# A change to a kernel

A Trainium2 kernel in raw Bass. Each change is traced through the code before it is run; then its result is given, and at the end why.

## The inputs

From the reference program:

~~~python
kernel_name = 'mk_flamingo_gated_d1_seqx_r4_4b00b1'
~~~

The reference program's inputs, by name, type and shape:

~~~text
x: float32 [8, 256, 512]
fside_S2_0: float32 [256]
ctx_2048: float32 [8, 256, 512]
g_xattn: float32 [1]
g_ffn: float32 [1]
L0_xattn_k: float32 [32, 512]
L0_ffn_router_w: float32 [512, 8]
L0_ffn_gate_w: float32 [8, 512, 1024]
L0_ffn_up_w: float32 [8, 512, 1024]
L0_ffn_down_w: float32 [8, 1024, 512]
~~~

## The kernel

This version passes the check below. Parts that the changes do not touch are left out, as marked.

~~~python
import concourse.bass as bass
from concourse import mybir
from contextlib import ExitStack
def flamingo_layer_kernel(
    nc: bass.Bass,
    x_rows: bass.AP,
    x_back: bass.AP,
    ctx_cols: bass.AP,
    ctx_back: bass.AP,
    skip: bass.AP,
    g_xattn: bass.AP,
    g_ffn: bass.AP,
    k: bass.AP,
    router_w: bass.AP,
    gate_w: bass.AP,
    up_w: bass.AP,
    down_w: bass.AP,
    out: bass.AP,
):
    f32 = mybir.dt.float32
    f32r = mybir.dt.float32r
    i32 = mybir.dt.int32
    bf16 = mybir.dt.bfloat16
    ALU = mybir.AluOpType
    ACT = mybir.ActivationFunctionType
    AX = mybir.AxisListType.X
    P = 128
    G, _, L = x_rows.shape
    H = k.shape[0]
    J = 8
    NB = P // (2 * J)
    LB = L // P
    COL = NB * J * J
    E, _, I = gate_w.shape
    IB = I // P
    TILES = G + E + 1
    G1 = G - 2
    SPARE = 2
    GS = G - 6
    SPACE = G1 + E + SPARE * E
    FILL = 3
    EPS = 1e-5
    ROWS = G * P
    NOBODY = 2 * ROWS
    KPAD = P + L
    ROW = L + 16
    CH = 4
    CW = LB * I // CH
    MW = CH * CW
    kparts = nc.dram_tensor("kparts", [H, 2, KPAD], f32)
    x2_dram = nc.dram_tensor("x2_dram", [G, P, L], f32)
    sorted_x = nc.dram_tensor("sorted_x", [FILL * (G - 2) * P, ROW], f32)
# ... lines 53 to 55 left out
    def put(name, shape, dt=f32, at=None):
        size = 2 if dt == bf16 else 4
        for n in shape[1:]:
            size *= n
        size = (size + 31) // 32 * 32
        if at is None:
            at = place
        t = nc.alloc_sbuf_tensor_at(name, shape, dt, offset=at[0])
        at[0] += size
        return t
    LINE, WIDE = 512, 2048
# ... lines 67 to 94 left out
    mark_act = put("mark_act", [P, 1])
# ... lines 96 to 98 left out
    ve1 = put("ve1", [P, 1])
# ... lines 100 to 103 left out
    ve2 = put("ve2", [P, 1])
# ... lines 105 to 149 left out
    prod = [put(f"prod{u}", [P, J + 1, LB * P], f32, half[u]) for u in range(2)]
# ... lines 151 to 209 left out
    with ctx:
        def sem(name):
            return ctx.enter_context(nc.semaphore(name))
        psum = [ctx.enter_context(nc.psum_tensor(f"bank{n}", [P, 512], f32)) for n in range(4)]
        pairs = [ctx.enter_context(nc.psum_tensor(f"pair{n}", [P, 1024], f32)) for n in range(2)]
# ... lines 215 to 248 left out
        s_var1 = sem("s_var1")
# ... lines 250 to 266 left out
        s_add2 = sem("s_add2")
# ... lines 268 to 277 left out
        s_ln1 = sem("s_ln1")
# ... lines 279 to 290 left out
        def wait(eng, s, value):
            if isinstance(value, int) and value <= 0:
                return
            eng.wait_ge(s, value)
        def stages(eng, body):
            for g in range(4):
                body(g, g % 2, g // 2)
            with eng.Fori(2, G // 2 - 1) as pair:
                body(2 * pair, 0, pair)
                body(2 * pair + 1, 1, pair)
            body(G - 2, 0, G // 2 - 1)
            body(G - 1, 1, G // 2 - 1)
        def blk(g, size=1):
            if isinstance(g, int):
                return slice(g * size, (g + 1) * size)
            return bass.ds(g * size, size)
        def known(g, test):
            return test(g) if isinstance(g, int) else True
        s_ready = [sem(f"s_ready_{n}") for n in ("gate", "up", "down")]
        def weight_chunk(kind, e, c):
            if kind < 2:
                w = gate_w if kind == 0 else up_w
                return w[blk(e), c * P:(c + 1) * P, :].rearrange("o p n -> (o p) n")
            rows = down_w[blk(e), 2 * c * P:(2 * c + 2) * P, :]
            return rows.rearrange("o (k p) n -> p (o k) n", p=P)
        def raw_chunk(kind, c):
            return raw[:, c, :] if kind < 2 else raw[:, c, :].rearrange("p (k n) -> p k n", k=2)
        GATE, UP, DOWN = range(3)
        ROUTE_STEPS = (4, 20, 24, 28, 41)
        def step(dve, n, instruction):
            instruction.then_inc(s_route, 1)
            dve.wait_ge(s_route, n)
        def pick_experts(dve, part, a, b):
            n = 0 if part == 0 else ROUTE_STEPS[1]
            V = nc.vector
# ... lines 326 to 335 left out
        def count_first(pe):
            pe.wait_ge(s_kv, 2 * G)
            pe.wait_ge(s_hot, 1)
            nc.tensor.matmul(v_bank[:, 0:(G1 + 1) * E], upper_b[:, :],
                             hot[:, 0:G1 + 1, :].rearrange("p g e -> p (g e)"), start=True, stop=False)
            for g in range(G1):
                nc.tensor.matmul(v_bank[:, (g + 1) * E:(G1 + 1) * E], ones_b[:, :],
                                        hot[:, g, :].unsqueeze(1).broadcast_to([P, G1 - g, E]),
                                        start=False, stop=False)
            for g in range(GS):
                last = nc.tensor.matmul(taken_bank, ones_b[:, :], hot[:, g, :], start=False, stop=(g == GS - 1))
            last.then_inc(s_cnt, 1)
        def count_last(pe):
            pe.wait_ge(s_hot, 2)
            nc.tensor.matmul(psum[2][:, 0:3 * E], upper_b[:, :],
                             hot[:, G1:G + 1, :].rearrange("p g e -> p (g e)"), start=True, stop=False)
            for g in range(2):
                last = nc.tensor.matmul(psum[2][:, (g + 1) * E:3 * E], ones_b[:, :],
                                        hot[:, G1 + g, :].unsqueeze(1).broadcast_to([P, 2 - g, E]),
                                        start=False, stop=(g == 1))
            last.then_inc(s_cnt, 1)
        def places_first(dve):
            n = ROUTE_STEPS[0]
            V = nc.vector
# ... lines 360 to 382 left out
        def choose(dve, groups):
            for g in groups:
                nc.vector.tensor_scalar(chosen[:, g, :], count_up[:, :], pos_f[:, g:g + 1], None, ALU.is_equal)\
                    .then_inc(s_choice, 1)
        def places_last(dve):
            n = ROUTE_STEPS[2]
            V = nc.vector
# ... lines 390 to 400 left out
        def tile_table(dve):
            n = ROUTE_STEPS[3]
            V = nc.vector
# ... lines 404 to 428 left out
        def scatter(eng, groups):
            for g in groups:
                nc.gpsimd.indirect_dma_start(
                    out=sorted_x[:, :], out_offset=bass.IndirectOffsetOnAxis(ap=pos[:, g:g + 1], axis=0),
                    in_=xn_rows[:, g * (L + 1):g * (L + 1) + ROW], in_offset=None).then_inc(s_scat, 16)
        def load_matrix(eng, kind, e, before=None, q_before=0):
            for c in range(CH):
                if before is not None:
                    eng.wait_ge(s_ready[before], q_before * CH + (c + 1))
                eng.dma_start(raw_chunk(kind, c), weight_chunk(kind, e, c)).then_inc(s_wraw[c], 16)
        def slot_parts(kind, slot, c):
            if kind == 2:
                return down_hi[:, c * CW:(c + 1) * CW], down_lo[:, c * CW:(c + 1) * CW]
            w = gate if kind == 0 else up
            o = slot * 2 * MW + c * CW
            return w[:, o:o + CW], w[:, o + MW:o + MW + CW]
        def first_raw(kind, c):
            return raw[:, c, :] if kind == GATE else up_raw[c][:, :]
        def first_high_parts(act, kind, chunks):
            for c in chunks:
                act.wait_ge(s_wraw[c] if kind == GATE else s_wup[c], 16)
                nc.scalar.activation(slot_parts(kind, 0, c)[0], first_raw(kind, c), ACT.Copy).then_inc(s_whi, 1)
        def first_low_parts(dve, kind, chunks):
            for c in chunks:
                hi, lo = slot_parts(kind, 0, c)
                dve.wait_ge(s_whi, kind * CH + c + 1)
                nc.vector.tensor_tensor(lo, first_raw(kind, c), hi.bitcast(f32), ALU.subtract)\
                    .then_inc(s_ready[kind], 1)
        gate_bank = pairs[0]
# ... lines 458 to 490 left out
        FIRST = 5
        def tiles(eng, body):
            eng.wait_ge(s_tab, 1)
            prior = eng.value_load(n_used[0:1, 0:1], min_val=G - 2, max_val=TILES - 2)
            last = eng.value_load(n_used[0:1, 1:2], min_val=G - 1, max_val=TILES - 1)
            body(0)
            with eng.Fori(1, TILES - 1) as t:
                with eng.If(t < last):
                    body(t)
            return last, prior
        def half_of(t, n):
            return t[:, n * (LB // 2):(n + 1) * (LB // 2), :].rearrange("p b t -> p (b t)")
        def flat(t):
            return t[:, :, :].rearrange("p b t -> p (b t)")
        with nc.Block() as block:
            @block.sync
            def _(eng):
                def rows(dram, g):
                    return dram[blk(g), :, :].rearrange("o p n -> (o p) n")
                def load_x(g, u, n):
                    wait(eng, s_xn, g - 1)
                    eng.dma_start(x_in[:, u, :], rows(x_back, g)).then_inc(s_x[u], 16)
                def load_cK(g, u):
                    wait(eng, s_kv, 2 * (g - 1))
                    eng.dma_start(cK[:, u, :], rows(ctx_back, g)).then_inc(s_cK[u], 16)
                def load_cT(g, u):
                    wait(eng, s_p, (g - 1) * 2 * LB)
                    wait(eng, s_skp, g - 1)
                    eng.dma_start(cT[:, u, :], rows(ctx_cols, g)).then_inc(s_c[u], 16)
                def load_t(g, u):
                    wait(eng, s_y, g * 2 * LB - 2 * LB)
                    back = bass.AP(kparts, 4 * g * KPAD + 1, [[1, P], [KPAD, 4], [1, L]])
                    eng.dma_start(strip[u][:, :, :].bitcast(f32), back).then_inc(s_t[u], 16)
                def load_t_first():
                    for hh, done in enumerate((s_tfirst, s_t[0])):
                        back = bass.AP(kparts, 2 * hh * KPAD + 1, [[1, P], [KPAD, 2], [1, L]])
                        eng.dma_start(strip[0][:, 2 * hh:2 * hh + 2, :].bitcast(f32), back).then_inc(done, 16)
                def store_x2(g, u):
                    eng.wait_ge(s_x2, g + 1)
                    eng.dma_start(rows(x2_dram, g), x_res[:, u, :]).then_inc(s_x2st[u], 16)
                def fill_rows(g):
                    eng.dma_start(sorted_x[blk(g - 1, FILL * P), :].rearrange("(k p) n -> p k n", p=P),
                                  fill[:, :].unsqueeze(1).broadcast_to([P, FILL, ROW])).then_inc(s_zfill, 16)
                def stage(g, u, n):
# ... lines 535 to 547 left out
                    if known(g, lambda g: 1 <= g < G - 1):
                        fill_rows(g)
                    if isinstance(g, int) and g == G - 1:
                        eng.wait_ge(s_khi, 2 * G)
                        eng.wait_ge(s_klo, 2 * G)
# ... lines 553 to 582 left out
                def load_three(q, before, q_before):
                    load_matrix(eng, GATE, q + 2, before, q_before)
                    load_matrix(eng, UP, q + 2, GATE, q + 2)
                    load_matrix(eng, DOWN, q + 1, UP, q + 2)
# ... lines 587 to 594 left out
            def _(eng):
# ... lines 596 to 613 left out
                for t, base0, stride in ((e_minus, 1 - E, 1), (bounds, 0, P), (iota_t, 0, 1)):
                    nc.gpsimd.iota(t[:, :], pattern=[[stride, t.shape[1]]], base=base0, channel_multiplier=0,
                                   allow_small_or_imprecise_dtypes=True).then_inc(s_const, 1)
                nc.gpsimd.iota(xn_all[:, :, L:L + 1], pattern=[[P, G]], base=0, channel_multiplier=1,
                               allow_small_or_imprecise_dtypes=True).then_inc(s_const, 1)
                nc.gpsimd.memset(hot[:, G1:G + 1, :], 0.0).then_inc(s_const, 1)
                nc.gpsimd.memset(xn_rows[:, G * (L + 1):], 0.0).then_inc(s_const, 1)
                eng.wait_ge(s_kpart, 1)
                nc.gpsimd.iota(count_up[:, :], pattern=[[1, P]], base=0, channel_multiplier=0,
                               allow_small_or_imprecise_dtypes=True).then_inc(s_count_up, 1)
                def skip_first(g, u, hh):
                    h = 2 * g + hh
                    eng.wait_ge(s_kv, h + 1)
                    wait(eng, s_skw, g - 1)
                    v = vc[:, u, :].rearrange("p (a r) -> p a r", r=2 * J)[:, :, hh * J:(hh + 1) * J]
                    same = kv[:, hh, :].rearrange("p (a d) -> p a d", d=J * J)[:, :, ::J + 1]
                    s_g = skip_b[:, blk(g, 2 * J)][:, hh * J:(hh + 1) * J]
                    nc.gpsimd.tensor_tensor(v, same, s_g.unsqueeze(1).broadcast_to([P, LB * NB, J]), ALU.mult)\
                        .then_inc(s_skip, 1)
                def kv_low(g, u, hh):
                    h = 2 * g + hh
                    eng.wait_ge(s_khi, h + 1)
                    if hh == 0:
                        wait(eng, s_add2, g - 2)
                    wait(eng, s_y, (h - 3) * LB)
                    nc.gpsimd.tensor_tensor(kv_lo[u][:, hh, :], kv[:, hh, :], kv_hi[u][:, hh, :].bitcast(f32),
                                            ALU.subtract).then_inc(s_klo, 1)
                def second_low():
                    some = slice(LB * COL // 2, LB * COL)
                    eng.wait_ge(s_khi, 2)
                    nc.gpsimd.tensor_tensor(kv_lo[0][:, 1, some], kv[:, 1, some],
                                            kv_hi[0][:, 1, some].bitcast(f32), ALU.subtract).then_inc(s_klo, 1)
                def skip_last(g, u, n):
                    eng.wait_ge(s_skc, g + 1)
                    eng.wait_ge(s_c[u], 16 * (n + 1))
                    wait(eng, s_att, g - 1)
                    nc.gpsimd.tensor_tensor(
                        prod[u][:, J, :].rearrange("p (a h j) -> p a h j", h=2, j=J),
                        cT[:, u, :].rearrange("p (a h j) -> p a h j", h=2, j=J),
                        skip_w[:, u, :, :].unsqueeze(3).broadcast_to([P, LB * NB, 2, J]), ALU.mult)\
                        .then_inc(s_skp, 1)
                def add_pairs(g, u):
                    eng.wait_ge(s_p, (g + 1) * 2 * LB)
                    nc.gpsimd.tensor_tensor(prod[u][:, 0:J // 2, :], prod[u][:, 0:J // 2, :],
                                            prod[u][:, J // 2:J, :], ALU.add).then_inc(s_add, 1)
                def add_half_pairs(g, u, hh):
                    eng.wait_ge(s_p, g * 2 * LB + (hh + 1) * LB)
                    terms = prod[u][:, 0:J, :].rearrange("p i (a r) -> p i a r", r=2 * J)[:, :, :, hh * J:(hh + 1) * J]
                    nc.gpsimd.tensor_tensor(terms[:, 0:J // 2], terms[:, 0:J // 2], terms[:, J // 2:J], ALU.add)\
                        .then_inc(s_add, 1)
                def before_conv(g, u):
                    for hh in range(2):
                        if isinstance(g, int) and g == 0 and hh == 0:
                            eng.wait_ge(s_small, 32)
                            eng.wait_ge(s_klo, 1)
                        skip_first(g, u, hh)
                        if isinstance(g, int) and g == 0:
                            if hh == 1:
                                second_low()
                        else:
                            kv_low(g, u, hh)
                        if isinstance(g, int) and g == 1 and hh == 0:
                            add_half_pairs(0, 0, 0)
                def stage(g, u, n):
                    if isinstance(g, int) and g == 1:
                        add_half_pairs(0, 0, 1)
                    elif known(g, lambda g: g >= 2):
                        add_pairs(g - 1, 1 - u)
                    if known(g, lambda g: g >= 1):
                        skip_last(g - 1, 1 - u, n - 1 + u)
                    if known(g, lambda g: g < G - 1):
                        before_conv(g + 1, 1 - u)
# ... lines 686 to 697 left out
                def after(place, *waits):
                    for s, value in waits:
                        wait(eng, s, value)
                    nc.gpsimd.tensor_tensor(mark_pool[:, place:place + 1], one, one, ALU.mult)
                def low_x(t):
                    eng.wait_ge(s_xT, t + 1)
                    if not isinstance(t, int):
                        nc.gpsimd.tensor_tensor(flat(xT_lo), xT_raw[:, :], flat(xT_hi).bitcast(f32),
                                                ALU.subtract).then_inc(s_xlo, 1)
                    wait(eng, s_held, t)
                    nc.gpsimd.tensor_tensor(id_next[:, :], xs[:, L:L + 1], one, ALU.mult).then_inc(s_next, 1)
                def out_rows(t):
                    eng.wait_ge(s_ys, t + 1)
                    eng.wait_ge(s_x2s, 16 * (t + 1))
                    nc.gpsimd.tensor_tensor(ys[:, :], ys[:, :], x2s[:, :], ALU.add).then_inc(s_yadd, 1)
                    after(1, (s_yadd, t + 1))
                    nc.gpsimd.indirect_dma_start(
                        out=out.rearrange("g p n -> (g p) n"),
                        out_offset=bass.IndirectOffsetOnAxis(ap=id_rows[:, 0:1], axis=0),
                        in_=ys[:, :], in_offset=None, bounds_check=ROWS - 1, oob_is_err=False).then_inc(s_out, 16)
                def tile(t):
                    eng.wait_ge(s_next, t + 1)
                    nc.gpsimd.tensor_tensor(id_held[:, :], id_next[:, :], one, ALU.mult).then_inc(s_held, 1)
                    if not isinstance(t, int):
                        eng.wait_ge(s_silu, t + 1)
                        eng.wait_ge(s_upc, t + 1)
# ... lines 724 to 726 left out
                        out_rows(t - 1)
                    eng.wait_ge(s_hT, t + 1)
                    nc.gpsimd.tensor_tensor(flat(hT_lo), mid[:, :], flat(hT_hi).bitcast(f32), ALU.subtract)\
                        .then_inc(s_hlo, 1)
                    after(0, (s_held, t + 1), (s_out, 16 * t))
                    nc.gpsimd.tensor_copy(id_rows[:, :], id_held[:, :]).then_inc(s_ids, 1)
                    after(2, (s_ids, t + 1))
                    nc.gpsimd.indirect_dma_start(
                        out=x2s[:, :], out_offset=None, in_=x2_dram[:, :, :].rearrange("g p n -> (g p) n"),
                        in_offset=bass.IndirectOffsetOnAxis(ap=id_rows[:, 0:1], axis=0),
                        bounds_check=ROWS - 1, oob_is_err=False).then_inc(s_x2s, 16)
                eng.wait_ge(s_log, G)
                nc.gpsimd.memset(x2s[:, :], 0.0).then_inc(s_clean, 1)
                eng.wait_ge(s_clean, 1)
                for u in range(2):
                    eng.wait_ge(s_x2st[u], 16 * (G // 2))
                eng.wait_ge(s_id_first, 16)
                nc.gpsimd.tensor_tensor(id_next[:, :], id_first[:, 0:1], one, ALU.mult).then_inc(s_next, 1)
                last, prior = tiles(eng, tile)
                after(0, (s_next, last + 1), (s_ready[DOWN], E * CH))
                nc.gpsimd.tensor_copy(id_end[:, :], id_next[:, :]).then_inc(s_id_end, 1)
                nc.gpsimd.memset(x2s_end[:, :], 0.0).then_inc(s_id_end, 1)
                eng.wait_ge(s_id_end, 2)
                nc.gpsimd.indirect_dma_start(
                    out=x2s_end[:, :], out_offset=None, in_=x2_dram[:, :, :].rearrange("g p n -> (g p) n"),
                    in_offset=bass.IndirectOffsetOnAxis(ap=id_end[:, 0:1], axis=0),
                    bounds_check=ROWS - 1, oob_is_err=False).then_inc(s_x2s_end, 16)
                out_rows(prior)
                eng.wait_ge(s_ys_end, 1)
                nc.gpsimd.indirect_dma_start(
                    out=out.rearrange("g p n -> (g p) n"),
                    out_offset=bass.IndirectOffsetOnAxis(ap=id_end[:, 0:1], axis=0),
                    in_=ys_end[:, :], in_offset=None, bounds_check=ROWS - 1, oob_is_err=False).then_inc(s_out_end, 16)
                eng.wait_ge(s_out, 16 * last)
            @block.scalar
            def _(act):
                def root1(g):
                    act.wait_ge(s_var1, g + 1)
                    nc.scalar.activation(sd1[:, :], ve1[:, :], ACT.Sqrt).then_inc(s_sd1, 1)
                def norm(dst, src, rs, nb, done):
                    nc.scalar.activation(dst, src, ACT.Identity, bias=nb[:, 0:1], scale=rs[:, 0:1]).then_inc(done, 1)
                def norm1(g, u):
                    act.wait_ge(s_nb1, g + 1)
                    wait(act, s_vtr, g)
                    norm(xn[:, :], x_in[:, u, :], rs1, nb1, s_xn)
                def norm2(g, u):
                    act.wait_ge(s_nb2, g + 1)
                    wait(act, s_x2tr, g - 1)
                    wait(act, s_xnc, g - 1)
                    norm(xn2[:, u, :], x_res[:, u, :], rs2, nb2, s_xn2)
                def xn2_out(g, u):
                    act.wait_ge(s_xn2, g + 1)
                    nc.scalar.activation(xn_all[:, blk(g), 0:L].rearrange("p o n -> p (o n)"), xn2[:, u, :],
                                         ACT.Copy).then_inc(s_xnc, 1)
                def k_high():
                    act.wait_ge(s_kin, 16)
                    nc.scalar.activation(k_hi[:, :], k_raw[:, :], ACT.Copy).then_inc(s_khalf, 1)
                def kv_high(g, u, hh):
                    h = 2 * g + hh
                    act.wait_ge(s_kv, h + 1)
                    wait(act, s_y, (h - 3) * LB)
                    nc.scalar.activation(kv_hi[u][:, hh, :], kv[:, hh, :], ACT.Copy).then_inc(s_khi, 1)
                def logits_out(g):
                    act.wait_ge(s_log, g + 1)
                    if known(g, lambda g: g < G - 2):
                        act.wait_ge(s_skf, g + 3)
                    nc.scalar.activation(logits[:, blk(g), :].rearrange("p o e -> p (o e)"), log_bank, ACT.Copy)\
                        .then_inc(s_logc, 1)
                def skip_out(g, u):
                    act.wait_ge(s_skf, g + 1)
                    wait(act, s_skp, g - 1)
                    nc.scalar.activation(skip_w[:, u, :, :].rearrange("p a h -> p (a h)"), skip_bank, ACT.Copy)\
                        .then_inc(s_skc, 1)
                def root2(g):
                    act.wait_ge(s_var2, g + 1)
                    nc.scalar.activation(sd2[:, :], ve2[:, :], ACT.Sqrt).then_inc(s_sd2, 1)
                def xn2T_out(g):
                    act.wait_ge(s_x2tr, g + 1)
                    wait(act, s_log, g)
                    nc.scalar.activation(xn2T[:, :, :].rearrange("p b t -> p (b t)"), x2T_bank, ACT.Copy)\
                        .then_inc(s_xn2T, 1)
                def stage(g, u, n):
# ... lines 809 to 819 left out
                    if known(g, lambda g: g < G - 2):
                        root1(g + 2)
                        norm1(g + 2, u)
                    if isinstance(g, int) and g == G - 1:
                        act.wait_ge(s_y, (G - 1) * 2 * LB)
                        first_high_parts(act, GATE, range(2))
                    if before:
                        root2(g - 1)
                        norm2(g - 1, 1 - u)
                        xn2_out(g - 1, 1 - u)
                    if isinstance(g, int) and g == G - 1:
                        first_high_parts(act, GATE, range(2, CH))
                act.dma_start(skip_b[:, :], bass.AP(skip.tensor, 0, [[0, P], [1, G * 2 * J]])).then_inc(s_small, 16)
# ... lines 833 to 857 left out
                logits_out(G - 1)
                nc.scalar.activation(mark_act[:, :], ones[:, 0:1], ACT.Silu)
                for n, (turned, done) in enumerate(((s_xtr0, s_xT0), (s_xtr, s_xT))):
                    act.wait_ge(turned, 1)
                    nc.scalar.activation(half_of(xT_hi_first, n), picked[n][:, 0:L // 2], ACT.Copy)\
                        .then_inc(done, 1)
                def load(t):
                    if not isinstance(t, int) or t > 1:
                        act.wait_ge(s_next, t)
                    at = at_one[0:1, 0:1] if isinstance(t, int) and t == 1 else tile_at[0:1, blk(t)]
                    place = bass.ds(act.value_load(at, min_val=0,
                                                   max_val=(FILL * (G - 2) - 1) * P), P)
                    act.dma_start(xs[:, :], sorted_x[place, 0:L + 1]).then_inc(s_xs, 16)
                def x_parts(t):
                    act.wait_ge(s_xtr, t + 1)
                    nc.scalar.activation(flat(xT_hi), x_bank[:, :], ACT.Copy)
                    wait(act, s_xlo, t)
                    nc.scalar.activation(xT_raw[:, :], x_bank[:, :], ACT.Copy).then_inc(s_xT, 1)
                def out_tile(t):
                    act.wait_ge(s_down, t + 1)
                    wait(act, s_out, 16 * t)
                    nc.scalar.activation(ys[:, :], out_bank[:, :], ACT.Copy, scale=tanh_f[:, 0:1]).then_inc(s_ys, 1)
                def tile(t):
                    if not isinstance(t, int):
                        act.wait_ge(s_gate, t + 1)
                        nc.scalar.activation(hid[:, :], gate_bank[:, :], ACT.Silu).then_inc(s_silu, 1)
                    if isinstance(t, int):
                        act.wait_ge(s_xtr, 2)
                        nc.scalar.activation(flat(xT_hi), x_bank[:, :], ACT.Copy).then_inc(s_xT, 1)
                        act.wait_ge(s_hid, 1)
                        nc.scalar.activation(mark_act[:, :], ones[:, 0:1], ACT.Copy).then_inc(s_upc, 1)
                    else:
                        act.wait_ge(s_up, t + 1)
                        wait(act, s_hlo, t)
# ... lines 892 to 918 left out
                out_tile(prior)
            @block.vector
            def _(dve):
                def norm_first(src, mv, ve, done, steps, g):
                    nc.vector.bn_stats(stats[:, :], src).then_inc(steps, 1)
                    dve.wait_ge(steps, 3 * g + 1)
                    nc.vector.tensor_copy(mark_dve[:, :], stats[:, 0:1])
                    nc.vector.bn_aggr(mv[:, :], stats[:, :]).then_inc(steps, 1)
                    dve.wait_ge(steps, 3 * g + 2)
                    nc.vector.tensor_scalar(ve[:, :], mv[:, 1:2], EPS, None, ALU.add).then_inc(done, 1)
                def norm_last(mv, sd, rs, nb, s_sd, s_norm, done, steps, g):
                    dve.wait_ge(s_sd, g + 1)
                    wait(dve, s_norm, g)
                    nc.vector.reciprocal(rs[:, :], sd[:, :]).then_inc(steps, 1)
                    dve.wait_ge(steps, 3 * g + 3)
                    nc.vector.tensor_scalar(nb[:, :], mv[:, 0:1], rs[:, 0:1], -1.0, ALU.mult, ALU.mult)\
                        .then_inc(done, 1)
                def ln1(g, u, n):
                    dve.wait_ge(s_x[u], 16 * (n + 1))
                    norm_first(x_in[:, u, :], mv1, ve1, s_var1, s_ln1, g)
                    norm_last(mv1, sd1, rs1, nb1, s_sd1, s_xn, s_nb1, s_ln1, g)
                def k_low():
                    dve.wait_ge(s_khalf, 1)
                    nc.vector.tensor_tensor(k_lo[:, :], k_raw[:, :], k_hi[:, :].bitcast(f32), ALU.subtract)\
                        .then_inc(s_kpart, 1)
                def outer(g, u, n, hh):
# ... lines 945 to 949 left out
                    wait(dve, s_klo, h - 1)
                    if isinstance(g, int) and g == 1 and hh == 1:
                        dve.wait_ge(s_klo0, 2)
                    wait(dve, s_skip, h - 1)
                    v = v_bank.rearrange("p (a r) -> p a r", r=2 * J)[:, :, hh * J:(hh + 1) * J]
                    c = cK[:, u, :].rearrange("p (a r) -> p a r", r=2 * J)[:, :, hh * J:(hh + 1) * J]
                    nc.vector.tensor_tensor(
                        kv[:, hh, :].rearrange("p (a i j) -> p a i j", i=J, j=J),
                        v.unsqueeze(3).broadcast_to([P, LB * NB, J, J]),
                        c.unsqueeze(2).broadcast_to([P, LB * NB, J, J]), ALU.mult).then_inc(s_kv, 1)
                def first_outer(hh):
                    dve.wait_ge(s_vtr, 1)
                    dve.wait_ge(s_cK[0], 16)
                    a = LB * NB // 2
                    v = v_bank.rearrange("p (a r) -> p a r", r=2 * J)[:, :, hh * J:(hh + 1) * J]
                    c = cK[:, 0, :].rearrange("p (a r) -> p a r", r=2 * J)[:, :, hh * J:(hh + 1) * J]
                    both = kv[:, hh, :].rearrange("p (a i j) -> p a i j", i=J, j=J)
                    for n, done in enumerate((s_kv0, s_kv)):
                        some = slice(n * a, (n + 1) * a)
                        nc.vector.tensor_tensor(both[:, some], v[:, some].unsqueeze(3).broadcast_to([P, a, J, J]),
                                                c[:, some].unsqueeze(2).broadcast_to([P, a, J, J]), ALU.mult)\
                            .then_inc(done, 1)
                def first_low(hh, n, high, done):
                    some = slice(n * (LB * COL // 2), (n + 1) * (LB * COL // 2))
                    dve.wait_ge(high, hh + 1)
                    nc.vector.tensor_tensor(kv_lo[0][:, hh, some], kv[:, hh, some],
                                            kv_hi[0][:, hh, some].bitcast(f32), ALU.subtract).then_inc(done, 1)
                def product(g, u, n, hh, lb):
                    h = 2 * g + hh
                    if hh == 0 and lb == 0:
                        dve.wait_ge(s_c[u], 16 * (n + 1))
                        wait(dve, s_att, g - 1)
                    dve.wait_ge(s_y, h * LB + lb + 1)
                    c = cT[:, u, lb * P:(lb + 1) * P].rearrange("p (b r) -> p b r", r=2 * J)
                    c = c[:, :, hh * J:(hh + 1) * J].unsqueeze(3).broadcast_to([P, NB, J, J])
                    dst = prod[u][:, 0:J, lb * P:(lb + 1) * P].rearrange("p i (b r) -> p b i r", r=2 * J)
                    nc.vector.tensor_tensor(dst[:, :, :, hh * J:(hh + 1) * J],
                                            y_bank[lb][:, :].rearrange("p (b i j) -> p b i j", i=J, j=J),
                                            c, ALU.mult).then_inc(s_p, 1)
                def residual(g, u, n):
                    if isinstance(g, int) and g == 0:
                        dve.wait_ge(s_tanh, 2)
                    dve.wait_ge(s_att, g + 1)
                    dve.wait_ge(s_r[u], 16 * (n + 1))
                    nc.vector.scalar_tensor_tensor(out=x_res[:, u, :], in0=att_bank, scalar=tanh_x[:, 0:1],
                                                   in1=x_res[:, u, :], op0=ALU.mult, op1=ALU.add)\
                        .then_inc(s_x2, 1)
                def ln2_first(g, u):
                    dve.wait_ge(s_x2, g + 1)
                    norm_first(x_res[:, u, :], mv2, ve2, s_var2, s_ln2, g)
                def ln2_last(g):
                    norm_last(mv2, sd2, rs2, nb2, s_sd2, s_xn2, s_nb2, s_ln2, g)
                def add_last_pairs(g, u):
                    dve.wait_ge(s_add, G + 1)
                    dve.wait_ge(s_p, (g + 1) * 2 * LB)
                    terms = prod[u][:, 0:J, :].rearrange("p i (a r) -> p i a r", r=2 * J)[:, :, :, J:2 * J]
                    nc.vector.tensor_tensor(terms[:, 0:J // 2], terms[:, 0:J // 2], terms[:, J // 2:J], ALU.add)\
                        .then_inc(s_add, 1)
                def add_fours(g, u):
                    dve.wait_ge(s_add, G + 2 if isinstance(g, int) and g == G - 1 else g + 2)
                    nc.vector.tensor_tensor(prod[u][:, 0:2, :], prod[u][:, 0:2, :], prod[u][:, 2:4, :], ALU.add)\
                        .then_inc(s_add2, 1)
                def skip_sum(g, u):
                    dve.wait_ge(s_skip, 2 * (g + 1))
                    wait(dve, s_skf, g - 1)
                    nc.vector.tensor_reduce(skip_r[:, u, :, :],
                                            vc[:, u, :].rearrange("p (a h i) -> p a h i", h=2, i=J), AX, ALU.add)\
                        .then_inc(s_skw, 1)
                def stage(g, u, n):
                    more = known(g, lambda g: g < G - 1)
                    before = known(g, lambda g: g >= 1)
                    final = isinstance(g, int) and g == G - 1
                    first = isinstance(g, int) and g == 0
                    product(g, u, n, 0, 0)
                    if first:
                        outer(1, 1, 0, 0)
                    product(g, u, n, 0, 1)
                    skip_sum(g, u)
                    if more and not first:
                        outer(g + 1, 1 - u, n + u, 0)
                    product(g, u, n, 0, 2)
                    if known(g, lambda g: g >= 2):
                        add_fours(g - 1, 1 - u)
                    if more:
                        outer(g + 1, 1 - u, n + u, 1)
                    if final:
                        pick_experts(dve, 0, 0, G1)
                    product(g, u, n, 0, 3)
                    if known(g, lambda g: g < G - 2):
                        ln1(g + 2, u, n + 1)
                    second = isinstance(g, int) and g == 1
                    if second:
                        product(g, u, n, 1, 0)
                        product(g, u, n, 1, 1)
                    if before:
                        residual(g - 1, 1 - u, n - 1 + u)
                    if not second:
                        product(g, u, n, 1, 0)
                    if final:
                        places_first(dve)
                    if before:
# ... lines 1051 to 1080 left out
                for n, (high, done) in enumerate(((s_xT0, s_xlo0), (s_xT, s_xlo))):
                    dve.wait_ge(high, 1)
                    nc.vector.tensor_tensor(half_of(xT_lo_first, n), picked[n][:, 0:L // 2],
                                            half_of(xT_hi_first, n).bitcast(f32), ALU.subtract).then_inc(done, 1)
                places_last(dve)
                first_low_parts(dve, UP, range(CH))
                tile_table(dve)
                def split_matrix(kind, slot, count, chunks=range(CH)):
                    for c in chunks:
                        hi, lo = slot_parts(kind, slot, c)
                        dve.wait_ge(s_wraw[c], count * 16)
                        nc.vector.tensor_copy(hi, raw[:, c, :]).then_inc(s_whi, 1)
                        dve.wait_ge(s_whi, count * CH + (c + 1))
                        nc.vector.tensor_tensor(lo, raw[:, c, :], hi.bitcast(f32), ALU.subtract)\
                            .then_inc(s_ready[kind], 1)
                dve.wait_ge(s_att, G)
# ... lines 1097 to 1099 left out
                dve.wait_ge(s_up, 1)
                nc.vector.tensor_tensor(hid[:, :], hid[:, :], up_bank[:, :], ALU.mult).then_inc(s_hid, 1)
                dve.wait_ge(s_xT, 2)
                nc.vector.tensor_tensor(flat(xT_lo), x_bank[:, :], flat(xT_hi).bitcast(f32), ALU.subtract)\
                    .then_inc(s_xlo, 1)
                split_matrix(DOWN, 0, 2, range(1, CH))
# ... lines 1106 to 1126 left out
                dve.wait_ge(s_up, last + 1)
                nc.vector.tensor_tensor(hid[:, :], hid[:, :], up_bank[:, :], ALU.mult).then_inc(s_hid_end, 1)
                for n in range(2):
                    dve.wait_ge(s_hi_end, n + 1)
                    nc.vector.tensor_tensor(hT_lo_end[:, n * LB:(n + 1) * LB, :].rearrange("p b t -> p (b t)"),
                                            h_bank[n][:, :], hT_hi_end[:, n * LB:(n + 1) * LB, :]
                                            .rearrange("p b t -> p (b t)").bitcast(f32), ALU.subtract)\
                        .then_inc(s_lo_end, 1)
                dve.wait_ge(s_down_end, 1)
                dve.wait_ge(s_x2s_end, 16)
                nc.vector.scalar_tensor_tensor(out=ys_end[:, :], in0=x_bank[:, :], scalar=tanh_f[:, 0:1],
                                               in1=x2s_end[:, :], op0=ALU.mult, op1=ALU.add).then_inc(s_ys_end, 1)
            @block.tensor
            def _(pe):
                def transposes(bank, src, done):
                    for b in range(LB):
                        last = nc.tensor.transpose(bank[:, b * P:(b + 1) * P], src(slice(b * P, (b + 1) * P)),
                                                   ident[:, :])
                    last.then_inc(done, 1)
                def keep_busy(n):
                    for _ in range(n):
                        nc.tensor.transpose(y_bank[3][:, 0:P], ident[:, :], ident[:, :])
                def v_in(g):
                    pe.wait_ge(s_xn, g + 1)
                    wait(pe, s_kv, 2 * g)
                    transposes(v_bank, lambda cols: xn[:, cols], s_vtr)
                def conv(g, u, n, hh, blocks):
                    h = 2 * g + hh
                    for lb in blocks:
                        halves = isinstance(g, int) and g == 0
                        if lb == 0:
                            pe.wait_ge(s_klo0 if halves else s_klo, h + 1)
                            if halves and hh == 0:
                                pe.wait_ge(s_tfirst, 16)
                            elif hh == 0 or halves:
                                pe.wait_ge(s_t[u], 16 * (n + 1))
                        if halves and lb == LB // 2:
                            pe.wait_ge(s_klo, h + 1)
                        wait(pe, s_p, (h - 1) * LB + lb + 1)
                        for mb in range(lb + 1):
                            d = lb - mb
                            for n, (t, v) in enumerate(((0, kv_hi), (0, kv_lo), (1, kv_hi))):
                                last = nc.tensor.matmul(
                                    y_bank[lb][:, :], strip[u][:, 2 * hh + t, d * P:(d + 1) * P],
                                    v[u][:, hh, mb * COL:(mb + 1) * COL],
                                    start=(mb == 0 and n == 0), stop=(mb == lb and n == 2))
                        last.then_inc(s_y, 1)
                def logits_of(g):
                    pe.wait_ge(s_xn2T, g + 1)
                    wait(pe, s_logc, g)
                    pe.wait_ge(s_skc, min(g + 2, G) if isinstance(g, int) else g + 2)
                    for b in range(LB):
                        last = nc.tensor.matmul(log_bank, xn2T[:, b, :], router[:, b, :],
                                                start=(b == 0), stop=(b == LB - 1))
                    last.then_inc(s_log, 1)
                def skip_turn(g, u):
                    pe.wait_ge(s_skw, g + 1)
                    wait(pe, s_skc, g)
                    nc.tensor.matmul(skip_bank, flip[:, :], skip_r[:, u, :, :].rearrange("p a h -> p (a h)"),
                                     start=True, stop=True).then_inc(s_skf, 1)
                def sum_heads(g, u):
                    five = isinstance(g, int) and g in (0, G - 1)
                    if five:
                        pe.wait_ge(s_add, 2 if g == 0 else G + 2)
                    else:
                        pe.wait_ge(s_add2, g)
                    pe.wait_ge(s_skp, g + 1)
                    wait(pe, s_x2, g)
                    terms = [0, 1, 2, 3, J] if five else [0, 1, J]
                    for lb in range(LB):
                        for i in terms:
                            last = nc.tensor.matmul(att_bank[:, lb * P:(lb + 1) * P],
                                                    prod[u][:, i, lb * P:(lb + 1) * P], ident[:, :],
                                                    start=(i == 0), stop=(i == J), is_transpose=True)
                    last.then_inc(s_att, 1)
                def x2_in(g, u):
                    pe.wait_ge(s_xn2, g + 1)
                    wait(pe, s_xn2T, g)
                    transposes(x2T_bank, lambda cols: xn2[:, u, cols], s_x2tr)
                def stage(g, u, n):
                    before = known(g, lambda g: g >= 1)
                    conv(g, u, n, 0, (0, 1, 2))
                    if isinstance(g, int) and g == 0:
                        v_in(1)
                    if known(g, lambda g: g >= 2):
                        logits_of(g - 2)
                    first = isinstance(g, int) and g == 0
                    second = isinstance(g, int) and g == 1
                    if not first:
                        skip_turn(g, u)
                    conv(g, u, n, 0, (3,))
                    if first:
                        skip_turn(g, u)
                    if before and not second:
                        sum_heads(g - 1, 1 - u)
                    conv(g, u, n, 1, (0,))
                    if isinstance(g, int) and g == G - 1:
                        count_first(pe)
                    conv(g, u, n, 1, (1,))
                    if second:
                        sum_heads(0, 0)
                    conv(g, u, n, 1, (2, 3))
                    if known(g, lambda g: g < G - 2):
                        v_in(g + 2)
                    if before:
                        x2_in(g - 1, 1 - u)
                pe.wait_ge(s_const, 9)
                keep_busy(18)
                v_in(0)
                keep_busy(26)
                stages(pe, stage)
                def expert_of(t):
                    return pe.value_load(tile_q[0:1, blk(t)], min_val=0, max_val=E - 1)
                def x_in_array(t):
                    pe.wait_ge(s_xs, 16 * t)
                    wait(pe, s_xT, t)
                    for b in range(LB):
                        last = nc.tensor.transpose(x_bank[:, b * P:(b + 1) * P], xs[:, b * P:(b + 1) * P],
                                                   ident[:, :])
                    last.then_inc(s_xtr, 1)
                def take(groups, blocks=range(LB), done=None):
                    for g in groups:
                        pe.wait_ge(s_choice, g + 1)
                        for b in blocks:
                            n, c = divmod(b, LB // 2)
                            last = nc.tensor.matmul(picked[n][:, c * P:(c + 1) * P], xn_all[:, g, b * P:(b + 1) * P],
                                                    chosen[:, g, :], start=(g == 0 and c == 0),
                                                    stop=(g == GS - 1 and c == LB // 2 - 1))
                    if done is not None:
                        last.then_inc(done, 1)
# ... lines 1257 to 1270 left out
                def project(bank, weights, slot, done):
                    for half in range(I // 512):
                        last = project_half(bank, weights, slot, (xT_hi, xT_lo), half)
                    last.then_inc(done, 1)
                x_first = (xT_hi_first, xT_lo_first)
                def down_part(bank, hi, lo, blocks):
                    for b in blocks:
                        for n, (a, w) in enumerate(((hi, down_hi), (hi, down_lo), (lo, down_hi))):
                            last = nc.tensor.matmul(bank[:, :], a[:, b, :], w[:, b * 512:(b + 1) * 512],
                                                    start=(b == 0 and n == 0), stop=(b == IB - 1 and n == 2))
                    return last
                def down(t):
                    q = expert_of(t)
                    pe.wait_ge(s_hlo, t + 1)
                    wait(pe, s_ys, t)
                    for c in range(CH):
                        pe.wait_ge(s_ready[DOWN], q * CH + (c + 1))
                        last = down_part(out_bank, hT_hi, hT_lo, (2 * c, 2 * c + 1))
                    last.then_inc(s_down, 1)
                def turn_hid():
                    for b in range(IB):
                        last = nc.tensor.transpose(h_bank[b // LB][:, (b % LB) * P:(b % LB + 1) * P],
                                                   hid[:, b * P:(b + 1) * P], ident[:, :])
                    last.then_inc(s_htr, 1)
                def front_of_first():
                    pe.wait_ge(s_xlo0, 1)
                    pe.wait_ge(s_x2, G)
                    project_half(gate_bank, gate, 0, x_first, 0, GATE)
                    project_half(gate_bank, gate, 0, x_first, 1).then_inc(s_gate, 1)
                    pe.wait_ge(s_logc, G)
                    project_half(up_bank, up, 0, x_first, 0, UP)
                    project_half(up_bank, up, 0, x_first, 1).then_inc(s_up, 1)
                    x_in_array(1)
                def gate_of(t):
                    q = expert_of(t)
                    pe.wait_ge(s_xlo, t + 1)
                    pe.wait_ge(s_silu, t)
                    pe.wait_ge(s_ready[GATE], (q + 1) * CH)
                    project(gate_bank, gate, q % 2, s_gate)
                def tile(t):
                    if isinstance(t, int):
                        pe.wait_ge(s_hid, 1)
                        turn_hid()
# ... lines 1314 to 1359 left out
_NAMES = {
# ... lines 1361 to 1364 left out
def kernel(**inputs):
# ... lines 1366 to 1371 left out
    def by_group(a):
        a = np.asarray(a).reshape(nb, groups, 16, length).transpose(1, 0, 2, 3)
        return a.reshape(groups, nb * 16, length)
# ... lines 1375 to 1383 left out
    for name, a in arrays.items():
        arrays[name] = a = np.ascontiguousarray(a)
        args.append(nc.dram_tensor(name, a.shape, mb.dt.from_np(a.dtype), kind="ExternalInput").ap())
    args.append(nc.dram_tensor("out", arrays["x_rows"].shape, mb.dt.float32, kind="ExternalOutput").ap())
# ... lines 1388 to 1391 left out
~~~

## The check

Each version is built for the chip and then run in the instruction-level simulator with its race detector on. The run must end, and the outputs must be finite and agree with the reference within bounds. A version can fail by a data race, a semaphore race, a deadlock, NaN or inf, wrong values, a read of memory that it has not written, or a refusal by the build. The simulator fills memory that was never written with NaN and refuses most reads of bytes that still belong to an earlier tile. The race detector takes semaphore waits and drains, with what follows from them, as order. Queue order serves between TensorE's matmuls and transposes, except in the row-tile case below; on another engine it does not order a compute instruction's write after an earlier compute instruction's read, whatever the distance. It also counts as data races, when nothing orders them, two engines on one PSUM bank and 32-partition quadrant, reads included; two matmuls from different row tiles of one tiling mode into one bank and quadrant; and two Pool instructions in which different Q7 cores both read or both write the same 16 partitions, the cores being counted from each operand's start partition. A wait on an engine's compute instruction covers its earlier compute instructions. Most reads of SBUF or PSUM bytes last written under another tensor's name are refused, padding included.

## Change 1, to the kernel above

~~~diff
--- before.py
+++ after.py
@@ -763,6 +763,8 @@
                 def root1(g):
                     act.wait_ge(s_var1, g + 1)
                     nc.scalar.activation(sd1[:, :], ve1[:, :], ACT.Sqrt).then_inc(s_sd1, 1)
+                    if isinstance(g, int) and g == 0:
+                        nc.scalar.activation(mark_act[:, :], ve1[:, :], ACT.Square, accum_out=ve2[:, :])
                 def norm(dst, src, rs, nb, done):
                     nc.scalar.activation(dst, src, ACT.Identity, bias=nb[:, 0:1], scale=rs[:, 0:1]).then_inc(done, 1)
                 def norm1(g, u):
~~~

### Trace

1. The diff has one hunk, in `root1` on ScalarE. For integer g == 0 only, it adds one `activation` with Square after the Sqrt. It reads `ve1` [P,1], writes `mark_act` [P,1], and writes its accumulator output into `ve2` [P,1]. It carries no `then_inc` and no wait of its own. No allocation, bank or semaphore is added.

2. When it runs. The ScalarE `stage` calls `root1(g + 2)` for g < G-2, so the arguments are 2, 3, ... and never the integer 0; inside `Fori` they are not integers. The call `root1(0)` is not printed: the ScalarE prologue, lines 833 to 857, is left out. The printed `norm_last` waits `s_sd1 >= g + 1` for each group, and only `root1` is shown incrementing `s_sd1`, so groups 0 and 1 need their own calls before the stages. The new instruction runs once, directly behind the first Sqrt.

3. Legality. All three operands are fp32 [P,1] tiles from `put`, in SBUF. The Trainium skill, "ScalarE: Activation LUTs", lists Square among the functions and says an ACTIVATE can give an accumulator output. Nothing printed makes the operands illegal.

4. First read of `ve1`. VectorE writes it in `norm_first`: `tensor_scalar(ve[:, :], mv[:, 1:2], EPS, None, ALU.add).then_inc(done, 1)`, with done = `s_var1`. The line `act.wait_ge(s_var1, 1)` stands ahead of both the Sqrt and the Square. The read comes after the write for group 0, under the name `ve1`, and the value is a finite variance plus EPS.

5. Next write of `ve1`. `ln1(1, ...)` runs `norm_first` again and overwrites `ve1`. Is that write ordered after the Square's read? The VectorE sequence by hand:
- group 0: `bn_stats` (s_ln1 = 1), `bn_aggr` (2), write `ve1` (s_var1 = 1), `wait_ge(s_sd1, 1)`, `wait(dve, s_xn, 0)` skipped, `reciprocal` (s_ln1 = 3), `nb1` (s_nb1 = 1).
- group 1: `wait_ge(s_x[1], 16)`, `bn_stats` (4), `bn_aggr` (5), write `ve1` (s_var1 = 2), and only then `wait_ge(s_sd1, 2)` and `wait(dve, s_xn, 1)`.

6. The wait that protected `ve1` so far is `s_sd1 >= 1`. It is incremented by the Sqrt, the only printed reader until now. A wait on a compute instruction covers its engine's earlier compute instructions, and the Square comes later, so this wait says nothing about it.

7. Could another wait cover the Square? The next ScalarE instruction with an increment in this chain is `norm1(0)`, which raises `s_xn` to 1. VectorE waits `s_xn >= 1` directly only in `norm_last` of group 1, after the write of step 5. An indirect path would do: `s_x[1]` comes from `load_x(1)`, whose guard `wait(eng, s_xn, g - 1)` has value 0 and is dropped by `wait`. The first load that carries `s_xn >= 1` is `load_x(2)`, too late.

8. The remaining path is the VectorE prologue. `first_outer` waits `s_vtr >= 1`, which `v_in(0)` raises after `pe.wait_ge(s_xn, 1)`; `k_low` waits `s_khalf`, raised by ScalarE's `k_high`. If such a call stood between `ln1(0)` and `ln1(1)`, and its ScalarE source followed the Square, the edge would exist. The order of those calls lies in lines 1051 to 1080, which are left out. On the printed lines, `ln1` itself holds no wait that orders the Square's read of `ve1` before the group 1 write: an unordered read and write across two engines.

9. `ve2`. Its first VectorE write is in `ln2_first(0)`, behind `s_x2 >= 1`. That chain runs back through `residual(0)`, `s_att`, `s_skp`, `s_skc`, `s_skf`, `s_skw`, `s_skip`, `s_kv`, `s_vtr` to `s_xn >= 1`. `norm1(0)` follows the Square on ScalarE, so its increment covers it. VectorE then overwrites the whole tile before `root2(0)` reads it behind `s_var2 >= 1`; the squared value never reaches an output.

10. `mark_act`. The later writers are the Silu after `logits_out(G - 1)` and the Copy in tile 0, both on ScalarE. `logits_out` waits `s_log >= G`, which descends from `s_xn2T`, raised by a ScalarE instruction far behind the Square. The printed lines show no reader.

11. Counts. No increment was added or moved, so every semaphore value is unchanged and no new wait can block.

12. Weighing. Values, counts and space are untouched, and `ve2` and `mark_act` are ordered by long chains. The open item is the late read of `ve1` against VectorE's write for group 1, which the printed waits `s_sd1 >= 1` and `s_x[1] >= 16` do not order. The unseen prologue order may supply a covering wait, which leaves a real chance of a pass. The forecast is a data race on `ve1`.

Verdict before the run: it fails with a data race (chance of passing: 42 in 100).

### Result

The version failed with a data race.

~~~text
RaceCondition: Single-core race (core 0)
WRITE(ve1_71) without proper synchronization with prior op READ(ve1_71) which is Activation instruction #6, but this WRITE is only synchronized with Activation instructions through #5.
Prior Instruction I-960 : ACT Activation out=[dt.float32@mark_act_67_set:[[1, 128], [1, 1]], dt.float32@ve2_76_set:[[1, 128], [1, 1]]] in=[dt.float32@ve1_71_set:[[1, 128], [1, 1]], 0, 1, 0] func=ActivationFunctionType.Square 
Current Instruction I-1432 : DVE TensorScalarPtr wait:S[s_ln1]>=5 out=[dt.float32@ve1_71_set:[[1, 128], [1, 1]]] in=[dt.float32@mv1_70_set+1:[[2, 128], [1, 1]], 0.00001] op0=AluOpType.add reverse0=False op1=AluOpType.bypass reverse1=False apply_transpose=False is_tensor_scalar_addr=False is_scalar_tensor_tensor=False is_tensor_tensor_scan=False negate_second_output=False  update:S[s_var1]++1
~~~

## Trying a fix

Step 6 found it: Activation #6, I-960, is the added Square, and the `ve1` write I-1432 is covered only through #5, the Sqrt that raises `s_sd1`. The Square's read needs to precede that increment; placing it ahead of the Sqrt supplies this without another semaphore.

~~~diff
--- before.py
+++ after.py
@@ -763,7 +763,7 @@
                 def root1(g):
                     act.wait_ge(s_var1, g + 1)
-                    nc.scalar.activation(sd1[:, :], ve1[:, :], ACT.Sqrt).then_inc(s_sd1, 1)
                     if isinstance(g, int) and g == 0:
                         nc.scalar.activation(mark_act[:, :], ve1[:, :], ACT.Square, accum_out=ve2[:, :])
+                    nc.scalar.activation(sd1[:, :], ve1[:, :], ACT.Sqrt).then_inc(s_sd1, 1)
                 def norm(dst, src, rs, nb, done):
                     nc.scalar.activation(dst, src, ACT.Identity, bias=nb[:, 0:1], scale=rs[:, 0:1]).then_inc(done, 1)
~~~

The Square still starts behind `s_var1 >= 1`, and the Sqrt's increment now covers it. `norm_last` of group 0 waits `s_sd1 >= 1` before group 1 rewrites `ve1`; the later VectorE write of `ve2` is covered too. No count or space changes. The remaining risk is a left-out access to `mark_act` that the first race hid, which is small. Chance of passing: 95 in 100.

The patched version passed the check.

The run reports no race once the Square precedes the Sqrt; the patched version was not run on a chip. The patch cures the fault and keeps the Square, its operands and all counts. It gives up the release of VectorE before the Square: for group 0, `s_sd1` now rises only after both reads. Another place to mend would be to leave the order and, for group 0, move the `s_sd1` increment onto the Square.

## Why change 1 failed

The deciding rule is the check's own: a wait on an engine's compute instruction covers its earlier compute instructions, not later ones. Before the change the Sqrt was both the last reader of `ve1` and the carrier of the increment, so the wait in `norm_last` of group 0 protected the next write.

On a chip the two accesses would also be unordered, but a changed value could reach only `mark_act`, which no printed line reads, and `ve2`, which VectorE overwrites before `root2` reads it; by the printed code only the checker objects (chip not run).

The trace in hindsight. Steps 5 to 7 decided it and hold. Step 2 inferred the unprinted call `root1(0)`; the message confirms it. Step 8 rested on the left-out VectorE prologue; the message settles that no covering wait precedes the group 1 write. Step 3's question of legality is settled by the build, which accepted the Square. Step 9 holds although the call `norm1(0)` is left out: `norm1(0)` waits `s_nb1 >= 1`, which VectorE raises only behind `s_sd1 >= 1`, so it must follow the Sqrt, and the Square stands directly behind the Sqrt. The patched version passed with the writes of `ve2` and `mark_act` in place, but there the Sqrt's increment orders them by shorter paths: VectorE's wait `s_sd1 >= 1` stands ahead of its write of `ve2`, and ScalarE's wait `s_var1 >= 2` in `root1(1)` descends from that wait and stands ahead of the printed later writers of `mark_act`. So the run does not test the longer chains of steps 9 and 10.

To carry over. When a new compute reader of a reused buffer is added behind the instruction that carries the semaphore increment, find the next writer and check that a wait ahead of it on its engine, its own or an earlier one, descends from the new reader or from a compute instruction or drain behind it on the reader's engine, or, if the writer is on the reader's own engine, that such a wait or an explicit drain stands between the two.
